# DLRM tower: a seventh table moves from gather to one-hot lookup, with regrouped packs, banks, staging and start-up order

A Trainium2 kernel in raw Bass, reviewed for correctness before it was run.

## The reference

~~~python
import numpy as np
import jax
import jax.numpy as jnp
def _softmax(x, axis=-1):
    return jax.nn.softmax(x, axis=axis)
def _gelu(x):
    return jax.nn.gelu(x, approximate=True)
def _silu(x):
    return jax.nn.silu(x)
def _sigmoid(x):
    return jax.nn.sigmoid(x)
def _layernorm(x, axis=-1, eps=1e-05):
    m = jnp.mean(x, axis=axis, keepdims=True)
    v = jnp.var(x, axis=axis, keepdims=True)
    return (x - m) / jnp.sqrt(v + eps)
def _scatter_add(tgt, idx, src, axis=0):
    return tgt.at[idx].add(src)
def _segment_sum(src, seg, n):
    return jax.ops.segment_sum(src, seg, n)
kernel_name = 'mk_dlrm_tower_d1_rec_r8_a98112'
def setup_inputs(seed: int=0):
    np.random.seed(seed)
    _w = jnp.asarray
    def _rec_inputs():
        import jax
        import jax.numpy as jnp
        _tk = jax.random.key(seed)
        ids = jnp.stack([jax.random.randint(jax.random.fold_in(_tk, 200 + f), (2048,), 0, v, jnp.int32) for f, v in enumerate([1000, 1000, 1000, 1000, 1250, 1250, 125000, 1000, 1000, 1000, 1250, 12500, 1000, 1000, 1250, 12500, 1250, 1000, 1250, 1000, 1250, 12500, 1250, 1000, 1000, 12500])], axis=1)
        tbl_0 = 0.05 * jax.random.normal(jax.random.fold_in(_tk, 500 + 0), (1000, 128), jnp.float32)
        tbl_1 = 0.05 * jax.random.normal(jax.random.fold_in(_tk, 500 + 1), (1000, 128), jnp.float32)
        tbl_2 = 0.05 * jax.random.normal(jax.random.fold_in(_tk, 500 + 2), (1000, 128), jnp.float32)
        tbl_3 = 0.05 * jax.random.normal(jax.random.fold_in(_tk, 500 + 3), (1000, 128), jnp.float32)
        tbl_4 = 0.05 * jax.random.normal(jax.random.fold_in(_tk, 500 + 4), (1250, 128), jnp.float32)
        tbl_5 = 0.05 * jax.random.normal(jax.random.fold_in(_tk, 500 + 5), (1250, 128), jnp.float32)
        tbl_6 = 0.05 * jax.random.normal(jax.random.fold_in(_tk, 500 + 6), (125000, 128), jnp.float32)
        tbl_7 = 0.05 * jax.random.normal(jax.random.fold_in(_tk, 500 + 7), (1000, 128), jnp.float32)
        tbl_8 = 0.05 * jax.random.normal(jax.random.fold_in(_tk, 500 + 8), (1000, 128), jnp.float32)
        tbl_9 = 0.05 * jax.random.normal(jax.random.fold_in(_tk, 500 + 9), (1000, 128), jnp.float32)
        tbl_10 = 0.05 * jax.random.normal(jax.random.fold_in(_tk, 500 + 10), (1250, 128), jnp.float32)
        tbl_11 = 0.05 * jax.random.normal(jax.random.fold_in(_tk, 500 + 11), (12500, 128), jnp.float32)
        tbl_12 = 0.05 * jax.random.normal(jax.random.fold_in(_tk, 500 + 12), (1000, 128), jnp.float32)
        tbl_13 = 0.05 * jax.random.normal(jax.random.fold_in(_tk, 500 + 13), (1000, 128), jnp.float32)
        tbl_14 = 0.05 * jax.random.normal(jax.random.fold_in(_tk, 500 + 14), (1250, 128), jnp.float32)
        tbl_15 = 0.05 * jax.random.normal(jax.random.fold_in(_tk, 500 + 15), (12500, 128), jnp.float32)
        tbl_16 = 0.05 * jax.random.normal(jax.random.fold_in(_tk, 500 + 16), (1250, 128), jnp.float32)
        tbl_17 = 0.05 * jax.random.normal(jax.random.fold_in(_tk, 500 + 17), (1000, 128), jnp.float32)
        tbl_18 = 0.05 * jax.random.normal(jax.random.fold_in(_tk, 500 + 18), (1250, 128), jnp.float32)
        tbl_19 = 0.05 * jax.random.normal(jax.random.fold_in(_tk, 500 + 19), (1000, 128), jnp.float32)
        tbl_20 = 0.05 * jax.random.normal(jax.random.fold_in(_tk, 500 + 20), (1250, 128), jnp.float32)
        tbl_21 = 0.05 * jax.random.normal(jax.random.fold_in(_tk, 500 + 21), (12500, 128), jnp.float32)
        tbl_22 = 0.05 * jax.random.normal(jax.random.fold_in(_tk, 500 + 22), (1250, 128), jnp.float32)
        tbl_23 = 0.05 * jax.random.normal(jax.random.fold_in(_tk, 500 + 23), (1000, 128), jnp.float32)
        tbl_24 = 0.05 * jax.random.normal(jax.random.fold_in(_tk, 500 + 24), (1000, 128), jnp.float32)
        tbl_25 = 0.05 * jax.random.normal(jax.random.fold_in(_tk, 500 + 25), (12500, 128), jnp.float32)
        _rk = jax.random.fold_in(_tk, 7)
        r_dense_features = -0.000520686 + 1.00062 * jax.random.normal(jax.random.fold_in(_rk, 101), (2048, 128), jnp.float32)
        W_top1 = 0.0405887 * jax.random.normal(jax.random.fold_in(_tk, 801), (607, 512), jnp.float32)
        W_top2 = 0.0441942 * jax.random.normal(jax.random.fold_in(_tk, 802), (512, 256), jnp.float32)
        W_top3 = 0.0625 * jax.random.normal(jax.random.fold_in(_tk, 803), (256, 1), jnp.float32)
        b_top1 = jnp.zeros((512,), jnp.float32)
        b_top2 = jnp.zeros((256,), jnp.float32)
        return (r_dense_features, ids, tbl_0, tbl_1, tbl_2, tbl_3, tbl_4, tbl_5, tbl_6, tbl_7, tbl_8, tbl_9, tbl_10, tbl_11, tbl_12, tbl_13, tbl_14, tbl_15, tbl_16, tbl_17, tbl_18, tbl_19, tbl_20, tbl_21, tbl_22, tbl_23, tbl_24, tbl_25, W_top1, b_top1, W_top2, b_top2, W_top3)
    r_dense_features, ids, tbl_0, tbl_1, tbl_2, tbl_3, tbl_4, tbl_5, tbl_6, tbl_7, tbl_8, tbl_9, tbl_10, tbl_11, tbl_12, tbl_13, tbl_14, tbl_15, tbl_16, tbl_17, tbl_18, tbl_19, tbl_20, tbl_21, tbl_22, tbl_23, tbl_24, tbl_25, W_top1, b_top1, W_top2, b_top2, W_top3 = _rec_inputs()
    def _L0_rec_setup():
        import jax, jax.numpy as jnp
        import numpy as np
        B, F, D = (2048, 26, 128)
        key = jax.random.key(seed)
        k1, k2 = jax.random.split(key)
        dense_features = jax.random.normal(k1, (B, D), dtype=jnp.float32)
        sparse_features = jax.random.normal(k2, (B, F, D), dtype=jnp.float32)
        return {'dense_features': dense_features, 'sparse_features': sparse_features}
    _L0_rec_all = _L0_rec_setup()
    _L0_rec_in = {k: v for k, v in _L0_rec_all.items() if k in ()}
    del _L0_rec_all
    return {'r_dense_features': r_dense_features, 'ids': ids, 'tbl_0': tbl_0, 'tbl_1': tbl_1, 'tbl_2': tbl_2, 'tbl_3': tbl_3, 'tbl_4': tbl_4, 'tbl_5': tbl_5, 'tbl_6': tbl_6, 'tbl_7': tbl_7, 'tbl_8': tbl_8, 'tbl_9': tbl_9, 'tbl_10': tbl_10, 'tbl_11': tbl_11, 'tbl_12': tbl_12, 'tbl_13': tbl_13, 'tbl_14': tbl_14, 'tbl_15': tbl_15, 'tbl_16': tbl_16, 'tbl_17': tbl_17, 'tbl_18': tbl_18, 'tbl_19': tbl_19, 'tbl_20': tbl_20, 'tbl_21': tbl_21, 'tbl_22': tbl_22, 'tbl_23': tbl_23, 'tbl_24': tbl_24, 'tbl_25': tbl_25, 'W_top1': W_top1, 'b_top1': b_top1, 'W_top2': W_top2, 'b_top2': b_top2, 'W_top3': W_top3}
def reference(r_dense_features, ids, tbl_0, tbl_1, tbl_2, tbl_3, tbl_4, tbl_5, tbl_6, tbl_7, tbl_8, tbl_9, tbl_10, tbl_11, tbl_12, tbl_13, tbl_14, tbl_15, tbl_16, tbl_17, tbl_18, tbl_19, tbl_20, tbl_21, tbl_22, tbl_23, tbl_24, tbl_25, W_top1, b_top1, W_top2, b_top2, W_top3):
    import jax
    import jax.numpy as jnp
    def _L0_rec_ref(dense_features, sparse_features):
        import jax, jax.numpy as jnp
        import numpy as np
        B, F, D = (2048, 26, 128)
        combined = jnp.concatenate([dense_features[:, None, :], sparse_features], axis=1)
        interactions = jnp.einsum('bfd,bgd->bfg', combined, combined)
        iu0, iu1 = np.triu_indices(F + 1, k=1)
        interactions_flat = interactions[:, iu0, iu1]
        return jnp.concatenate([dense_features, interactions_flat], axis=1)
    e = jnp.stack([tbl_0[ids[:, 0]], tbl_1[ids[:, 1]], tbl_2[ids[:, 2]], tbl_3[ids[:, 3]], tbl_4[ids[:, 4]], tbl_5[ids[:, 5]], tbl_6[ids[:, 6]], tbl_7[ids[:, 7]], tbl_8[ids[:, 8]], tbl_9[ids[:, 9]], tbl_10[ids[:, 10]], tbl_11[ids[:, 11]], tbl_12[ids[:, 12]], tbl_13[ids[:, 13]], tbl_14[ids[:, 14]], tbl_15[ids[:, 15]], tbl_16[ids[:, 16]], tbl_17[ids[:, 17]], tbl_18[ids[:, 18]], tbl_19[ids[:, 19]], tbl_20[ids[:, 20]], tbl_21[ids[:, 21]], tbl_22[ids[:, 22]], tbl_23[ids[:, 23]], tbl_24[ids[:, 24]], tbl_25[ids[:, 25]]], axis=1)
    z = _L0_rec_ref(r_dense_features, e)
    z = z.reshape(z.shape[0], -1)
    h = jnp.concatenate([z, r_dense_features], axis=1)
    h = jnp.maximum(h @ W_top1 + b_top1, 0.0)
    h = jnp.maximum(h @ W_top2 + b_top2, 0.0)
    y = h @ W_top3
    return y
_drawn_inputs = setup_inputs
def setup_inputs(seed=0):
    import zlib
    import numpy as np
    out = dict(_drawn_inputs(seed))
    spreads = {'b_top1': (0.0, 0.1), 'b_top2': (0.0, 0.1)}
    factors = {}
    for name, (base, spread) in spreads.items():
        noise = np.random.default_rng([zlib.crc32(name.encode()), seed]).standard_normal(out[name].shape)
        drawn = base * np.exp(spread * noise) if base else spread * noise
        out[name] = jnp.asarray(drawn.astype(out[name].dtype))
    for name, factor in factors.items():
        out[name] = (out[name] * factor).astype(out[name].dtype)
    return out
~~~

## The kernel before

This version passed the check below.

~~~python
import concourse.bass as bass
from concourse import mybir
from contextlib import ExitStack
P = 128
D = 128
BATCH = 2048
TILES = BATCH // P
TURNS = TILES // 2
SPAN = 2 * P
TABLES = 26
SLOTS = TABLES + 1
LOOKUP_TABLES = [0, 1, 2, 3, 7, 8]
LOOKUPS = len(LOOKUP_TABLES)
LOOKUP_ROWS = 1000
BLOCK = 125
BLOCKS = LOOKUP_ROWS // BLOCK
COUPLES = LOOKUPS // 2
HOTS = 3
GATHER_TABLES = [t for t in range(TABLES) if t not in LOOKUP_TABLES]
GATHERS = len(GATHER_TABLES)
ROW_SLOTS = 1 + GATHERS
PACK = 4
PACKS = -(-ROW_SLOTS // PACK)
QUADS = 4
GROUPS = P // QUADS
HALF = GROUPS // 2
GRAM_COLS = SLOTS - 1
COLS = 7
TERMS = COLS + 1
HIDDEN1, HIDDEN2 = 512, 256
CHUNKS1, CHUNKS2 = HIDDEN1 // P, HIDDEN2 // P
STEPS = CHUNKS1 + CHUNKS2 + 1
WIDTH = 1024
W_ITEMS = ["w1", "w1", "w1", "w1 last", "dense"]
ITEMS = LOOKUPS + len(W_ITEMS)
T_PACKS = [2, 3]
BANK_ORDER = ([("lookup", t) for t in range(HOTS)] + [("pack", 0, k) for k in T_PACKS]
              + [("lookup", t) for t in range(HOTS, LOOKUPS)] + [("pack", 1, k) for k in T_PACKS])
assert len(BANK_ORDER) % 2 == 0 and LOOKUPS == 2 * HOTS
def build(nc, dense, ids, lookup_ids, gather_tables, lookup_tables, w_terms, b1, w2, b2, w3, out):
    fp32, f32r, i32 = mybir.dt.float32, mybir.dt.float32r, mybir.dt.int32
    ACT = mybir.ActivationFunctionType
    ALU = mybir.AluOpType
    with ExitStack() as ctx:
        def sbuf(name, shape, dtype=fp32):
            return ctx.enter_context(nc.sbuf_tensor(name, shape, dtype))
        def psum(name, shape):
            return ctx.enter_context(nc.psum_tensor(name, shape, fp32))
        def sem(name):
            return ctx.enter_context(nc.semaphore(name))
        idx = [sbuf(f"idx{b}", [P, TABLES], i32) for b in range(2)]
        rows = [sbuf(f"rows{b}", [P, ROW_SLOTS, D]) for b in range(2)]
        vecT = sbuf("vecT", [P, SPAN, SLOTS])
        terms_high = sbuf("terms_high", [P, TERMS, SPAN], f32r)
        terms_low = sbuf("terms_low", [P, TERMS, SPAN], f32r)
        h2 = sbuf("h2", [P, CHUNKS2, SPAN])
        y = sbuf("y", [1, SPAN])
        w1_high = sbuf("w1_high", [P, TERMS, HIDDEN1], f32r)
        w1_low = sbuf("w1_low", [P, TERMS, HIDDEN1], f32r)
        w_dense = sbuf("w_dense", [P, HIDDEN1])
        w2s = sbuf("w2s", [P, CHUNKS1, HIDDEN2])
        w3s = sbuf("w3s", [P, CHUNKS2])
        b1s = sbuf("b1s", [P, CHUNKS1])
        b2s = sbuf("b2s", [P, CHUNKS2])
        ident = sbuf("ident", [P, P])
        table_high = [sbuf(f"table_high{t}", [BLOCK, BLOCKS, D], f32r) for t in range(LOOKUPS)]
        table_low = [sbuf(f"table_low{t}", [BLOCK, BLOCKS, D], f32r) for t in range(LOOKUPS)]
        onehot = [sbuf(f"onehot{n}", [BLOCK, BLOCKS, SPAN], f32r) for n in range(HOTS)]
        row_number = sbuf("row_number", [P, BLOCKS])
        lids = sbuf("lids", [LOOKUPS, SPAN], i32)
        lidf = sbuf("lidf", [LOOKUPS, SPAN], f32r)
        pick = sbuf("pick", [LOOKUPS, LOOKUPS, P], f32r)
        stage = [sbuf(f"stage{n}", [P, WIDTH]) for n in range(2)]
        terms = stage[0][:, :].rearrange("p (j s) -> p j s", j=TERMS)
        h1 = stage[1][:, :].rearrange("p (c s) -> p c s", c=CHUNKS1)
        psT = [psum(f"psT{n}", [P, 512]) for n in range(2)]
        psI = [psum(f"psI{n}", [P, 512]) for n in range(2)]
        psG = [psum(f"psG{n}", [P, 512]) for n in range(2)]
        psM = [psum(f"psM{n}", [P, 512]) for n in range(2)]
        idx_in = [sem(f"idx_in{b}") for b in range(2)]
        dense_in = [sem(f"dense_in{b}") for b in range(2)]
        gathered = [sem(f"gathered{b}") for b in range(2)]
        gathering = sem("gathering")
        constants_in = sem("constants_in")
        lids_in = sem("lids_in")
        lids_taken = sem("lids_taken")
        table_in = [sem(f"table_in{t}") for t in range(LOOKUPS)]
        stage_in = [sem(f"stage_in{n}") for n in range(2)]
        ident_zeroed = sem("ident_zeroed")
        ident_ready = sem("ident_ready")
        row_number_ready = sem("row_number_ready")
        pick_ready = sem("pick_ready")
        w_dense_ready = sem("w_dense_ready")
        item_high = sem("item_high")
        item_low = sem("item_low")
        terms_zeroed = sem("terms_zeroed")
        ids_spread = sem("ids_spread")
        onehot_ready = sem("onehot_ready")
        looked_up = sem("looked_up")
        lookup_moved = sem("lookup_moved")
        pack_ready = sem("pack_ready")
        packs_moved = [sem("even_packs_moved"), sem("odd_packs_moved")]
        gram_ready = sem("gram_ready")
        gram_moved = sem("gram_moved")
        terms_high_ready = sem("terms_high_ready")
        terms_low_ready = sem("terms_low_ready")
        mlp_ready = sem("mlp_ready")
        mlp_moved = sem("mlp_moved")
        y_stored = sem("y_stored")
        block = ctx.enter_context(nc.Block())
        def bank(*use):
            if use in BANK_ORDER:
                return psT[BANK_ORDER.index(use) % 2]
            return psG[use[2] % 2]
        def pack_slots(k):
            return min(PACK, ROW_SLOTS - k * PACK)
        def raw_table(t):
            return vecT[0:BLOCK, :, :].rearrange("p s v -> p (s v)")[:, t * WIDTH:(t + 1) * WIDTH]
        def item(n):
            raw = stage[n % 2]
            if n < LOOKUPS:
                flat = "p k d -> p (k d)"
                return (raw_table(n), table_high[n][:, :, :].rearrange(flat),
                        table_low[n][:, :, :].rearrange(flat))
            n -= LOOKUPS
            kind = W_ITEMS[n]
            if kind == "dense":
                return w_dense[:, :], w1_high[:, COLS, :], w1_low[:, COLS, :]
            if kind == "w1 last":
                return raw[:, 0:HIDDEN1], w1_high[:, COLS - 1, :], w1_low[:, COLS - 1, :]
            flat = "p j h -> p (j h)"
            return (raw[:, :], w1_high[:, 2 * n:2 * n + 2, :].rearrange(flat),
                    w1_low[:, 2 * n:2 * n + 2, :].rearrange(flat))
        @block.sync
        def _(sp):
            def load_idx(turn, b):
                sp.dma_start(idx[b][:, :], ids[bass.ds(turn * SPAN + b * P, P), :]).then_inc(idx_in[b], 16)
            def load_dense(turn, b):
                sp.dma_start(rows[b][:, 0, :], dense[bass.ds(turn * SPAN + b * P, P), :]).then_inc(dense_in[b], 16)
            def load_lids(turn):
                sp.dma_start(lids[:, :], lookup_ids[:, bass.ds(turn * SPAN, SPAN)]).then_inc(lids_in, 16)
            load_idx(0, 0)
            load_lids(0)
            load_idx(0, 1)
            load_dense(0, 0)
            load_dense(0, 1)
            for n in range(ITEMS):
                if n >= LOOKUPS + 2:
                    sp.wait_ge(item_low, n - 1)
                if n < LOOKUPS:
                    src = lookup_tables[n].rearrange("(k p) d -> p k d", p=BLOCK)
                    dst = raw_table(n).rearrange("p (k d) -> p k d", k=BLOCKS)
                else:
                    kind = W_ITEMS[n - LOOKUPS]
                    first = COLS if kind == "dense" else 2 * (n - LOOKUPS)
                    count = 1 if kind == "w1 last" else 2
                    src = w_terms[:, first:first + count, :]
                    dst = stage[n % 2][:, 0:count * HIDDEN1].rearrange("p (j h) -> p j h", j=count)
                sp.dma_start(dst, src).then_inc(table_in[n] if n < LOOKUPS else stage_in[n % 2], 16)
                if n == LOOKUPS + 1:
                    sp.wait_ge(lids_taken, 1)
                    load_lids(1)
            def loads(turn, more):
                for b in range(2):
                    sp.wait_ge(gathered[b], turn * (16 * GATHERS))
                    load_idx(turn, b)
                    sp.wait_ge(pack_ready, turn * (2 * PACKS) - (1 - b) * PACKS)
                    load_dense(turn, b)
                    if b == 0 and more:
                        sp.wait_ge(lids_taken, turn + 1)
                        load_lids(turn + 1)
            with sp.Fori(1, TURNS - 1) as turn:
                loads(turn, True)
            loads(TURNS - 1, False)
        @block.gpsimd
        def _(pool):
            def gather(b):
                for s, t in enumerate(gather_tables):
                    f = GATHER_TABLES[s]
                    pool.indirect_dma_start(
                        out=rows[b][:, 1 + s, :], out_offset=None, in_=t,
                        in_offset=bass.IndirectOffsetOnAxis(ap=idx[b][:, f:f + 1], axis=0),
                    ).then_inc(gathered[b], 16)
            pool.memset(ident[:, :], 0.0).then_inc(ident_zeroed, 1)
            pool.iota(row_number[:, :], pattern=[[BLOCK, BLOCKS]], base=0, channel_multiplier=1,
                      allow_small_or_imprecise_dtypes=True).then_inc(row_number_ready, 1)
            pool.wait_ge(ident_zeroed, 1)
            pool.affine_select(out=ident[:, :], in_=ident[:, :], compare_op=ALU.not_equal, fill=1.0,
                               base=0, pattern=[[-1, P]], channel_multiplier=1).then_inc(ident_ready, 1)
            pool.wait_ge(idx_in[0], 16)
            gather(0)
            pool.wait_ge(idx_in[1], 16)
            gather(1)
            with pool.Fori(1, TURNS) as turn:
                for b in range(2):
                    pool.wait_ge(idx_in[b], turn * 16 + 16)
                    pool.wait_ge(pack_ready, turn * (2 * PACKS) - (1 - b) * PACKS)
                    pool.sem_inc(gathering, 1)
                    gather(b)
        @block.tensor
        def _(pe):
            def spread_ids(turn, q, first=False):
                if q == 2:
                    pe.wait_ge(onehot_ready, turn * LOOKUPS + 2)
                elif not first:
                    pe.wait_ge(onehot_ready, turn * LOOKUPS)
                for n in range(2):
                    last = pe.matmul(psI[q % 2][:, n * SPAN:(n + 1) * SPAN], pick[:, 2 * q + n, :],
                                     lidf[:, :], start=True, stop=True)
                last.then_inc(ids_spread, 1)
            def wait_packs(turn, b, n):
                each = PACKS // 2
                pe.wait_ge(packs_moved[(n - 1) % 2], turn * (2 * each) + b * each + (n + 1) // 2)
            def bank_empty(turn, *use, first=False):
                if use not in BANK_ORDER:
                    b, k = use[1:]
                    if k >= PACK:
                        wait_packs(turn, b, k - PACK + 1)
                    elif b == 1 or not first:
                        pe.wait_ge(gram_moved, turn * 4 + 2 * b - 1 + k % 2)
                    return
                at = BANK_ORDER.index(use) - 2
                if at >= 0:
                    before = BANK_ORDER[at]
                    if before[0] == "lookup":
                        pe.wait_ge(lookup_moved, turn * LOOKUPS + before[1] + 1)
                    else:
                        wait_packs(turn, before[1], before[2] + 1)
            def look_up(turn, t, first=False):
                bank_empty(turn, "lookup", t)
                if first:
                    pe.wait_ge(item_low, t + 1)
                pe.wait_ge(onehot_ready, turn * LOOKUPS + t + 1)
                o = bank("lookup", t)[:, 0:SPAN]
                for k in range(BLOCKS):
                    hot = onehot[t % HOTS][:, k, :]
                    pe.matmul(o, table_high[t][:, k, :], hot, start=k == 0, stop=False)
                    last = pe.matmul(o, table_low[t][:, k, :], hot, start=False, stop=k == BLOCKS - 1)
                last.then_inc(looked_up, 1)
            def transpose(turn, b, first=False):
                pe.wait_ge(gathered[b], turn * (16 * GATHERS) + 16 * GATHERS)
                pe.wait_ge(dense_in[b], turn * 16 + 16)
                for k in range(PACKS):
                    bank_empty(turn, "pack", b, k, first=first)
                    for s in range(pack_slots(k)):
                        last = pe.transpose(bank("pack", b, k)[:, s * P:(s + 1) * P],
                                            rows[b][:, k * PACK + s, :], ident[:, :])
                    last.then_inc(pack_ready, 1)
            def gram(turn, b, half):
                if half == 0:
                    wait_packs(turn, b, PACKS - 1)
                    wait_packs(turn, b, PACKS)
                    pe.wait_ge(lookup_moved, turn * LOOKUPS + LOOKUPS)
                for g in range(HALF):
                    for s in range(QUADS):
                        at = b * P + GROUPS * s + HALF * half + g
                        last = pe.matmul(
                            psG[half][32 * s:32 * s + SLOTS, g * GRAM_COLS:(g + 1) * GRAM_COLS],
                            vecT[:, at, :], vecT[:, at, 1:SLOTS], start=True, stop=True)
                last.then_inc(gram_ready, 1)
            def layer1(m, c):
                if c == 0:
                    pe.wait_ge(terms_high_ready, m * 2 + 2)
                if c >= 2:
                    pe.wait_ge(mlp_moved, m * STEPS + c - 1)
                w = slice(c * P, (c + 1) * P)
                o = psM[c % 2][:, 0:SPAN]
                for j in range(TERMS):
                    pe.matmul(o, w1_high[:, j, w], terms_high[:, j, :], start=j == 0, stop=False)
                    pe.matmul(o, w1_low[:, j, w], terms_high[:, j, :], start=False, stop=False)
                if c == 0:
                    pe.wait_ge(terms_low_ready, m * 2 + 2)
                for j in range(TERMS):
                    last = pe.matmul(o, w1_high[:, j, w], terms_low[:, j, :], start=False, stop=j == TERMS - 1)
                last.then_inc(mlp_ready, 1)
            def layer2(m, c):
                pe.wait_ge(mlp_moved, m * STEPS + CHUNKS1)
                for k in range(CHUNKS1):
                    last = pe.matmul(psM[c % 2][:, 0:SPAN], w2s[:, k, c * P:(c + 1) * P], h1[:, k, :],
                                     start=k == 0, stop=k == CHUNKS1 - 1)
                last.then_inc(mlp_ready, 1)
            def layer3(m):
                pe.wait_ge(mlp_moved, m * STEPS + CHUNKS1 + CHUNKS2)
                for k in range(CHUNKS2):
                    last = pe.matmul(psM[0][0:1, 0:SPAN], w3s[:, k:k + 1], h2[:, k, :],
                                     start=k == 0, stop=k == CHUNKS2 - 1)
                last.then_inc(mlp_ready, 1)
            pe.wait_ge(pick_ready, 1)
            pe.wait_ge(lids_taken, 1)
            for q in range(COUPLES):
                spread_ids(0, q, True)
            for t in range(HOTS):
                look_up(0, t, True)
            pe.wait_ge(ident_ready, 1)
            transpose(0, 0, True)
            for t in range(HOTS, LOOKUPS):
                look_up(0, t, True)
            pe.wait_ge(lids_taken, 2)
            spread_ids(1, 0)
            spread_ids(1, 1)
            gram(0, 0, 0)
            gram(0, 0, 1)
            transpose(0, 1)
            gram(0, 1, 0)
            gram(0, 1, 1)
            spread_ids(1, 2)
            pe.wait_ge(item_low, ITEMS)
            pe.wait_ge(constants_in, 16 * 4)
            def turn_up_to_packs(turn, more):
                for t in range(HOTS):
                    look_up(turn, t)
                transpose(turn, 0)
                look_up(turn, 3)
                layer1(turn - 1, 0)
                look_up(turn, 4)
                layer1(turn - 1, 1)
                look_up(turn, 5)
                if more:
                    pe.wait_ge(lids_taken, turn + 2)
                    spread_ids(turn + 1, 0)
                    spread_ids(turn + 1, 1)
                gram(turn, 0, 0)
                layer1(turn - 1, 2)
                gram(turn, 0, 1)
                layer1(turn - 1, 3)
                transpose(turn, 1)
            with pe.Fori(1, TURNS - 1) as turn:
                turn_up_to_packs(turn, True)
                layer2(turn - 1, 0)
                spread_ids(turn + 1, 2)
                gram(turn, 1, 0)
                layer2(turn - 1, 1)
                gram(turn, 1, 1)
                layer3(turn - 1)
            last_turn = TURNS - 1
            turn_up_to_packs(last_turn, False)
            gram(last_turn, 1, 0)
            gram(last_turn, 1, 1)
            for m in range(last_turn - 1, last_turn + 1):
                if m == last_turn:
                    pe.wait_ge(mlp_moved, m * STEPS)
                    for c in range(CHUNKS1):
                        layer1(m, c)
                for c in range(CHUNKS2):
                    layer2(m, c)
                layer3(m)
        @block.vector
        def _(dve):
            def pack(turn, b, first=False):
                if not first:
                    dve.wait_ge(gram_moved, turn * 4 - 2 + 2 * b)
                for k in range(0, PACKS, 2):
                    n = pack_slots(k)
                    dve.wait_ge(pack_ready, turn * (2 * PACKS) + b * PACKS + k + 1)
                    dve.tensor_copy(vecT[:, b * P:(b + 1) * P, k * PACK:k * PACK + n],
                                    bank("pack", b, k)[:, 0:n * P].rearrange("d (s p) -> d p s", s=n))\
                       .then_inc(packs_moved[0], 1)
            def make_onehot(turn, t, first=False):
                dve.wait_ge(ids_spread, turn * COUPLES + t // 2 + 1)
                if not first:
                    dve.wait_ge(looked_up, turn * LOOKUPS + t - HOTS + 1)
                for k in range(BLOCKS):
                    last = dve.tensor_scalar(onehot[t % HOTS][:, k, :],
                                             psI[(t // 2) % 2][0:BLOCK, (t % 2) * SPAN:(t % 2 + 1) * SPAN],
                                             row_number[0:BLOCK, k:k + 1], None, ALU.is_equal)
                last.then_inc(onehot_ready, 1)
            def low_item(n):
                raw, high, low = item(n)
                if n >= LOOKUPS and W_ITEMS[n - LOOKUPS] == "dense":
                    both = stage[n % 2]
                    dve.wait_ge(stage_in[n % 2], 16 * ((n - LOOKUPS) // 2 + 1))
                    dve.tensor_tensor(w_dense[:, :], both[:, 0:HIDDEN1], both[:, HIDDEN1:2 * HIDDEN1],
                                      ALU.add).then_inc(w_dense_ready, 1)
                dve.wait_ge(item_high, n + 1)
                dve.tensor_tensor(low, raw, high.bitcast(fp32), ALU.subtract).then_inc(item_low, 1)
            def low_terms(tile, b):
                dve.wait_ge(terms_high_ready, tile + 1)
                at = slice(b * P, (b + 1) * P)
                dve.tensor_tensor(terms_low[:, :, at], terms, terms_high[:, :, at].bitcast(fp32),
                                  ALU.subtract).then_inc(terms_low_ready, 1)
            dve.wait_ge(ident_ready, 1)
            dve.tensor_copy(pick[:, :, :],
                            ident[0:LOOKUPS, 0:LOOKUPS].unsqueeze(2).to_broadcast([LOOKUPS, LOOKUPS, P]))\
               .then_inc(pick_ready, 1)
            dve.wait_ge(row_number_ready, 1)
            for t in range(HOTS):
                make_onehot(0, t, True)
                low_item(t)
            for t in range(HOTS, LOOKUPS):
                low_item(t)
            for n in range(LOOKUPS, LOOKUPS + 2):
                low_item(n)
            make_onehot(0, HOTS)
            pack(0, 0, True)
            for t in range(HOTS + 1, LOOKUPS):
                make_onehot(0, t)
            for n in range(LOOKUPS + 2, ITEMS):
                low_item(n)
            dve.wait_ge(item_low, ITEMS)
            dve.memset(terms, 0.0).then_inc(terms_zeroed, 1)
            make_onehot(1, 0)
            make_onehot(1, 1)
            pack(0, 1, True)
            low_terms(0, 0)
            make_onehot(1, 2)
            def one_turn(turn, more):
                make_onehot(turn, 3)
                pack(turn, 0)
                low_terms(turn * 2 - 1, 1)
                make_onehot(turn, 4)
                make_onehot(turn, 5)
                if more:
                    make_onehot(turn + 1, 0)
                    make_onehot(turn + 1, 1)
                pack(turn, 1)
                low_terms(turn * 2, 0)
            with dve.Fori(1, TURNS - 1) as turn:
                one_turn(turn, True)
                make_onehot(turn + 1, 2)
            one_turn(TURNS - 1, False)
            low_terms(TURNS * 2 - 1, 1)
        @block.scalar
        def _(act):
            def take_lids(turn, first=False):
                act.wait_ge(lids_in, turn * 16 + 16)
                if not first:
                    act.wait_ge(ids_spread, turn * COUPLES)
                act.activation(lidf[:, :], lids[:, :], ACT.Copy).then_inc(lids_taken, 1)
            def high_item(n):
                raw, high, _ = item(n)
                if n >= LOOKUPS and W_ITEMS[n - LOOKUPS] == "dense":
                    act.wait_ge(w_dense_ready, 1)
                elif n < LOOKUPS:
                    act.wait_ge(table_in[n], 16)
                else:
                    act.wait_ge(stage_in[n % 2], 16 * ((n - LOOKUPS) // 2 + 1))
                act.activation(high, raw, ACT.Copy).then_inc(item_high, 1)
            def move_lookup(turn, t):
                act.wait_ge(looked_up, turn * LOOKUPS + t + 1)
                act.activation(vecT[:, :, ROW_SLOTS + t], bank("lookup", t)[:, 0:SPAN], ACT.Copy)\
                   .then_inc(lookup_moved, 1)
            def pack(turn, b):
                for k in range(1, PACKS, 2):
                    n = pack_slots(k)
                    act.wait_ge(pack_ready, turn * (2 * PACKS) + b * PACKS + k + 1)
                    act.activation(vecT[:, b * P:(b + 1) * P, k * PACK:k * PACK + n],
                                   bank("pack", b, k)[:, 0:n * P].rearrange("d (s p) -> d p s", s=n), ACT.Copy)\
                       .then_inc(packs_moved[1], 1)
            def spread(turn, b, half, first=False):
                if half == 0 and not first:
                    act.wait_ge(terms_low_ready, turn * 2 + b)
                act.wait_ge(gram_ready, turn * 4 + 2 * b + half + 1)
                if half == 0:
                    act.activation(terms[:, COLS, :], vecT[:, b * P:(b + 1) * P, 0], ACT.Copy)
                for r in range(QUADS):
                    n = min(COLS, GRAM_COLS - COLS * r)
                    for s in range(QUADS):
                        at = GROUPS * s + HALF * half
                        last = act.activation(
                            terms[32 * r:32 * r + SLOTS, 0:n, at:at + HALF],
                            psG[half][32 * s:32 * s + SLOTS, 0:HALF * GRAM_COLS]
                            .rearrange("f (g v) -> f v g", v=GRAM_COLS)[:, COLS * r:COLS * r + n, :], ACT.Copy)
                last.then_inc(gram_moved, 1)
            def high_terms(turn, b, first=False):
                act.wait_ge(gram_moved, turn * 4 + 2 * b + 2)
                if not first:
                    act.wait_ge(mlp_ready, (turn - 1) * STEPS + CHUNKS1)
                act.activation(terms_high[:, :, b * P:(b + 1) * P], terms, ACT.Copy).then_inc(terms_high_ready, 1)
            def relu1(m, c):
                act.wait_ge(mlp_ready, m * STEPS + c + 1)
                act.activation(h1[:, c, :], psM[c % 2][:, 0:SPAN], ACT.Relu, bias=b1s[:, c:c + 1])\
                   .then_inc(mlp_moved, 1)
            def relu2(m, c):
                act.wait_ge(mlp_ready, m * STEPS + CHUNKS1 + c + 1)
                act.activation(h2[:, c, :], psM[c % 2][:, 0:SPAN], ACT.Relu, bias=b2s[:, c:c + 1])\
                   .then_inc(mlp_moved, 1)
            def store_y(m):
                act.wait_ge(mlp_ready, m * STEPS + STEPS)
                act.wait_ge(y_stored, m * 16 + 16)
                act.activation(y[:, :], psM[0][0:1, 0:SPAN], ACT.Copy).then_inc(mlp_moved, 1)
                act.wait_ge(mlp_moved, m * STEPS + STEPS)
                act.dma_start(out[:, bass.ds(m * SPAN, SPAN)], y[:, :]).then_inc(y_stored, 16)
            act.sem_inc(y_stored, 16)
            act.dma_start(w3s[:, :], w3).then_inc(constants_in, 16)
            act.dma_start(b1s[:, :], b1).then_inc(constants_in, 16)
            act.dma_start(b2s[:, :], b2).then_inc(constants_in, 16)
            act.dma_start(w2s[:, :, :], w2.rearrange("(k p) n -> p k n", p=P)).then_inc(constants_in, 16)
            take_lids(0, True)
            for n in range(LOOKUPS):
                high_item(n)
            take_lids(1)
            for n in range(LOOKUPS, LOOKUPS + 2):
                high_item(n)
            act.wait_ge(item_low, LOOKUPS)
            for t in range(HOTS):
                move_lookup(0, t)
            pack(0, 0)
            for t in range(HOTS, LOOKUPS):
                move_lookup(0, t)
            for n in range(LOOKUPS + 2, ITEMS):
                high_item(n)
            act.wait_ge(constants_in, 16 * 4)
            act.wait_ge(terms_zeroed, 1)
            spread(0, 0, 0, True)
            spread(0, 0, 1)
            high_terms(0, 0, True)
            pack(0, 1)
            spread(0, 1, 0)
            spread(0, 1, 1)
            high_terms(0, 1, True)
            def turn_up_to_packs(turn, more):
                pack(turn, 0)
                if more:
                    take_lids(turn + 1)
                move_lookup(turn, 3)
                relu1(turn - 1, 0)
                move_lookup(turn, 4)
                relu1(turn - 1, 1)
                move_lookup(turn, 5)
                spread(turn, 0, 0)
                relu1(turn - 1, 2)
                spread(turn, 0, 1)
                relu1(turn - 1, 3)
                high_terms(turn, 0)
                pack(turn, 1)
            for t in range(HOTS):
                move_lookup(1, t)
            with act.Fori(1, TURNS - 1) as turn:
                turn_up_to_packs(turn, True)
                relu2(turn - 1, 0)
                spread(turn, 1, 0)
                relu2(turn - 1, 1)
                spread(turn, 1, 1)
                high_terms(turn, 1)
                move_lookup(turn + 1, 0)
                store_y(turn - 1)
                for t in range(1, HOTS):
                    move_lookup(turn + 1, t)
            last_turn = TURNS - 1
            turn_up_to_packs(last_turn, False)
            spread(last_turn, 1, 0)
            spread(last_turn, 1, 1)
            high_terms(last_turn, 1)
            for m in range(last_turn - 1, last_turn + 1):
                if m == last_turn:
                    for c in range(CHUNKS1):
                        relu1(m, c)
                for c in range(CHUNKS2):
                    relu2(m, c)
                store_y(m)
            act.wait_ge(y_stored, 16 * (TURNS + 1))
def kernel(**inputs):
    import numpy as np
    import concourse.bacc as bacc
    from concourse.bass_utils import run_bass_kernel_spmd
    nc = bacc.Bacc("TRN2", target_bir_lowering=False, num_devices=1)
    arrays = {}
    def give(name, a):
        a = np.ascontiguousarray(a)
        arrays[name] = a
        return nc.dram_tensor(name, a.shape, mybir.dt.from_np(a.dtype), kind="ExternalInput").ap()
    vector_of_slot = [0] + [1 + t for t in GATHER_TABLES + LOOKUP_TABLES]
    w1 = np.asarray(inputs["W_top1"])
    n_pairs = SLOTS * (SLOTS - 1) // 2
    row_of_pair = {}
    for f in range(SLOTS):
        for g in range(f + 1, SLOTS):
            row_of_pair[f, g] = D + len(row_of_pair)
    w_terms = np.zeros((P, COLS + 2, HIDDEN1), w1.dtype)
    for f in range(SLOTS):
        for g in range(f + 1, SLOTS):
            r, j = divmod(g - 1, COLS)
            u, v = sorted((vector_of_slot[f], vector_of_slot[g]))
            w_terms[32 * r + f, j] = w1[row_of_pair[u, v]]
    w_terms[:, COLS] = w1[:D]
    w_terms[:, COLS + 1] = w1[D + n_pairs:]
    ids = np.asarray(inputs["ids"])
    out = nc.dram_tensor("y_out", (1, BATCH), mybir.dt.float32, kind="ExternalOutput").ap()
    build(nc,
          give("dense", inputs["r_dense_features"]), give("ids", ids),
          give("lookup_ids", ids[:, LOOKUP_TABLES].T),
          [give(f"tbl_{t}", inputs[f"tbl_{t}"]) for t in GATHER_TABLES],
          [give(f"tbl_{t}", inputs[f"tbl_{t}"]) for t in LOOKUP_TABLES],
          give("w_terms", w_terms),
          give("b1", np.asarray(inputs["b_top1"]).reshape(CHUNKS1, P).T),
          give("w2", inputs["W_top2"]),
          give("b2", np.asarray(inputs["b_top2"]).reshape(CHUNKS2, P).T),
          give("w3", np.asarray(inputs["W_top3"]).reshape(CHUNKS2, P).T),
          out)
    r = run_bass_kernel_spmd(nc, [arrays], core_ids=[0])
    return r.results[0]["y_out"].reshape(BATCH, 1)
~~~

## The change

Table 9 also has 1000 rows, so the change looks it up by one-hot matmul instead of gathering it. That leaves 19 gathers per tile and five full packs instead of six. The raw seventh table no longer fits in `vecT`, so it passes through the two stage buffers ahead of the weights, counted from `IN_VECT`. One-hot buffers, id-spread couples, PSUM bank order and pack counts are generalised to an odd number of lookups, and the second load and conversion of lookup ids move later in the start-up.

~~~diff
--- before.py
+++ after.py
@@ -8,15 +8,18 @@
 TURNS = TILES // 2
 SPAN = 2 * P
 TABLES = 26
 SLOTS = TABLES + 1
-LOOKUP_TABLES = [0, 1, 2, 3, 7, 8]
+LOOKUP_TABLES = [0, 1, 2, 3, 7, 8, 9]
 LOOKUPS = len(LOOKUP_TABLES)
 LOOKUP_ROWS = 1000
 BLOCK = 125
 BLOCKS = LOOKUP_ROWS // BLOCK
-COUPLES = LOOKUPS // 2
+COUPLES = -(-LOOKUPS // 2)
 HOTS = 3
+HOT_PLACE = [t % HOTS for t in range(LOOKUPS)]
+HOT_BEFORE = [(1, max(u for u in range(LOOKUPS) if HOT_PLACE[u] == t)) for t in range(HOTS)]
+HOT_BEFORE += [(0, t - HOTS) for t in range(HOTS, LOOKUPS)]
 GATHER_TABLES = [t for t in range(TABLES) if t not in LOOKUP_TABLES]
 GATHERS = len(GATHER_TABLES)
 ROW_SLOTS = 1 + GATHERS
 PACK = 4
@@ -30,14 +33,15 @@
 HIDDEN1, HIDDEN2 = 512, 256
 CHUNKS1, CHUNKS2 = HIDDEN1 // P, HIDDEN2 // P
 STEPS = CHUNKS1 + CHUNKS2 + 1
 WIDTH = 1024
+IN_VECT = 6
 W_ITEMS = ["w1", "w1", "w1", "w1 last", "dense"]
 ITEMS = LOOKUPS + len(W_ITEMS)
-T_PACKS = [2, 3]
-BANK_ORDER = ([("lookup", t) for t in range(HOTS)] + [("pack", 0, k) for k in T_PACKS]
-              + [("lookup", t) for t in range(HOTS, LOOKUPS)] + [("pack", 1, k) for k in T_PACKS])
-assert len(BANK_ORDER) % 2 == 0 and LOOKUPS == 2 * HOTS
+T_PACKS = [[2, 3], [2, 3, 4]]
+BANK_ORDER = ([("lookup", t) for t in range(HOTS)] + [("pack", 0, k) for k in T_PACKS[0]]
+              + [("lookup", t) for t in range(HOTS, LOOKUPS)] + [("pack", 1, k) for k in T_PACKS[1]])
+assert len(BANK_ORDER) % 2 == 0 and COUPLES % 2 == 0
 def build(nc, dense, ids, lookup_ids, gather_tables, lookup_tables, w_terms, b1, w2, b2, w3, out):
     fp32, f32r, i32 = mybir.dt.float32, mybir.dt.float32r, mybir.dt.int32
     ACT = mybir.ActivationFunctionType
     ALU = mybir.AluOpType
@@ -83,9 +87,9 @@
         gathering = sem("gathering")
         constants_in = sem("constants_in")
         lids_in = sem("lids_in")
         lids_taken = sem("lids_taken")
-        table_in = [sem(f"table_in{t}") for t in range(LOOKUPS)]
+        table_in = [sem(f"table_in{t}") for t in range(IN_VECT)]
         stage_in = [sem(f"stage_in{n}") for n in range(2)]
         ident_zeroed = sem("ident_zeroed")
         ident_ready = sem("ident_ready")
         row_number_ready = sem("row_number_ready")
@@ -119,9 +123,9 @@
         def item(n):
             raw = stage[n % 2]
             if n < LOOKUPS:
                 flat = "p k d -> p (k d)"
-                return (raw_table(n), table_high[n][:, :, :].rearrange(flat),
+                return (raw_table(n) if n < IN_VECT else raw[0:BLOCK, :], table_high[n][:, :, :].rearrange(flat),
                         table_low[n][:, :, :].rearrange(flat))
             n -= LOOKUPS
             kind = W_ITEMS[n]
             if kind == "dense":
@@ -144,21 +148,21 @@
             load_idx(0, 1)
             load_dense(0, 0)
             load_dense(0, 1)
             for n in range(ITEMS):
-                if n >= LOOKUPS + 2:
+                if n >= IN_VECT + 2:
                     sp.wait_ge(item_low, n - 1)
                 if n < LOOKUPS:
                     src = lookup_tables[n].rearrange("(k p) d -> p k d", p=BLOCK)
-                    dst = raw_table(n).rearrange("p (k d) -> p k d", k=BLOCKS)
+                    dst = item(n)[0].rearrange("p (k d) -> p k d", k=BLOCKS)
                 else:
                     kind = W_ITEMS[n - LOOKUPS]
                     first = COLS if kind == "dense" else 2 * (n - LOOKUPS)
                     count = 1 if kind == "w1 last" else 2
                     src = w_terms[:, first:first + count, :]
                     dst = stage[n % 2][:, 0:count * HIDDEN1].rearrange("p (j h) -> p j h", j=count)
-                sp.dma_start(dst, src).then_inc(table_in[n] if n < LOOKUPS else stage_in[n % 2], 16)
-                if n == LOOKUPS + 1:
+                sp.dma_start(dst, src).then_inc(table_in[n] if n < IN_VECT else stage_in[n % 2], 16)
+                if n == ITEMS - 1:
                     sp.wait_ge(lids_taken, 1)
                     load_lids(1)
             def loads(turn, more):
                 for b in range(2):
@@ -199,19 +203,20 @@
                     gather(b)
         @block.tensor
         def _(pe):
             def spread_ids(turn, q, first=False):
-                if q == 2:
-                    pe.wait_ge(onehot_ready, turn * LOOKUPS + 2)
+                if q >= 2:
+                    pe.wait_ge(onehot_ready, turn * LOOKUPS + 2 * (q - 1))
                 elif not first:
-                    pe.wait_ge(onehot_ready, turn * LOOKUPS)
-                for n in range(2):
+                    pe.wait_ge(onehot_ready, turn * LOOKUPS - (LOOKUPS - 2 * (COUPLES - 1) if q == 0 else 0))
+                for n in range(min(2, LOOKUPS - 2 * q)):
                     last = pe.matmul(psI[q % 2][:, n * SPAN:(n + 1) * SPAN], pick[:, 2 * q + n, :],
                                      lidf[:, :], start=True, stop=True)
                 last.then_inc(ids_spread, 1)
             def wait_packs(turn, b, n):
-                each = PACKS // 2
-                pe.wait_ge(packs_moved[(n - 1) % 2], turn * (2 * each) + b * each + (n + 1) // 2)
+                odd = (n - 1) % 2
+                each = PACKS // 2 if odd else -(-PACKS // 2)
+                pe.wait_ge(packs_moved[odd], turn * (2 * each) + b * each + (n + 1) // 2)
             def bank_empty(turn, *use, first=False):
                 if use not in BANK_ORDER:
                     b, k = use[1:]
                     if k >= PACK:
@@ -232,9 +237,9 @@
                     pe.wait_ge(item_low, t + 1)
                 pe.wait_ge(onehot_ready, turn * LOOKUPS + t + 1)
                 o = bank("lookup", t)[:, 0:SPAN]
                 for k in range(BLOCKS):
-                    hot = onehot[t % HOTS][:, k, :]
+                    hot = onehot[HOT_PLACE[t]][:, k, :]
                     pe.matmul(o, table_high[t][:, k, :], hot, start=k == 0, stop=False)
                     last = pe.matmul(o, table_low[t][:, k, :], hot, start=False, stop=k == BLOCKS - 1)
                 last.then_inc(looked_up, 1)
             def transpose(turn, b, first=False):
@@ -286,16 +291,18 @@
                                      start=k == 0, stop=k == CHUNKS2 - 1)
                 last.then_inc(mlp_ready, 1)
             pe.wait_ge(pick_ready, 1)
             pe.wait_ge(lids_taken, 1)
-            for q in range(COUPLES):
+            for q in range(COUPLES - 1):
                 spread_ids(0, q, True)
             for t in range(HOTS):
                 look_up(0, t, True)
             pe.wait_ge(ident_ready, 1)
             transpose(0, 0, True)
             for t in range(HOTS, LOOKUPS):
                 look_up(0, t, True)
+                if t == HOTS:
+                    spread_ids(0, COUPLES - 1)
             pe.wait_ge(lids_taken, 2)
             spread_ids(1, 0)
             spread_ids(1, 1)
             gram(0, 0, 0)
@@ -310,12 +317,14 @@
                 for t in range(HOTS):
                     look_up(turn, t)
                 transpose(turn, 0)
                 look_up(turn, 3)
+                spread_ids(turn, 3)
                 layer1(turn - 1, 0)
                 look_up(turn, 4)
                 layer1(turn - 1, 1)
                 look_up(turn, 5)
+                look_up(turn, 6)
                 if more:
                     pe.wait_ge(lids_taken, turn + 2)
                     spread_ids(turn + 1, 0)
                     spread_ids(turn + 1, 1)
@@ -357,19 +366,20 @@
                        .then_inc(packs_moved[0], 1)
             def make_onehot(turn, t, first=False):
                 dve.wait_ge(ids_spread, turn * COUPLES + t // 2 + 1)
                 if not first:
-                    dve.wait_ge(looked_up, turn * LOOKUPS + t - HOTS + 1)
+                    back, before = HOT_BEFORE[t]
+                    dve.wait_ge(looked_up, turn * LOOKUPS - back * LOOKUPS + before + 1)
                 for k in range(BLOCKS):
-                    last = dve.tensor_scalar(onehot[t % HOTS][:, k, :],
+                    last = dve.tensor_scalar(onehot[HOT_PLACE[t]][:, k, :],
                                              psI[(t // 2) % 2][0:BLOCK, (t % 2) * SPAN:(t % 2 + 1) * SPAN],
                                              row_number[0:BLOCK, k:k + 1], None, ALU.is_equal)
                 last.then_inc(onehot_ready, 1)
             def low_item(n):
                 raw, high, low = item(n)
                 if n >= LOOKUPS and W_ITEMS[n - LOOKUPS] == "dense":
                     both = stage[n % 2]
-                    dve.wait_ge(stage_in[n % 2], 16 * ((n - LOOKUPS) // 2 + 1))
+                    dve.wait_ge(stage_in[n % 2], 16 * ((n - IN_VECT) // 2 + 1))
                     dve.tensor_tensor(w_dense[:, :], both[:, 0:HIDDEN1], both[:, HIDDEN1:2 * HIDDEN1],
                                       ALU.add).then_inc(w_dense_ready, 1)
                 dve.wait_ge(item_high, n + 1)
                 dve.tensor_tensor(low, raw, high.bitcast(fp32), ALU.subtract).then_inc(item_low, 1)
@@ -387,15 +397,14 @@
                 make_onehot(0, t, True)
                 low_item(t)
             for t in range(HOTS, LOOKUPS):
                 low_item(t)
-            for n in range(LOOKUPS, LOOKUPS + 2):
-                low_item(n)
+            low_item(LOOKUPS)
             make_onehot(0, HOTS)
             pack(0, 0, True)
             for t in range(HOTS + 1, LOOKUPS):
                 make_onehot(0, t)
-            for n in range(LOOKUPS + 2, ITEMS):
+            for n in range(LOOKUPS + 1, ITEMS):
                 low_item(n)
             dve.wait_ge(item_low, ITEMS)
             dve.memset(terms, 0.0).then_inc(terms_zeroed, 1)
             make_onehot(1, 0)
@@ -408,8 +417,9 @@
                 pack(turn, 0)
                 low_terms(turn * 2 - 1, 1)
                 make_onehot(turn, 4)
                 make_onehot(turn, 5)
+                make_onehot(turn, 6)
                 if more:
                     make_onehot(turn + 1, 0)
                     make_onehot(turn + 1, 1)
                 pack(turn, 1)
@@ -429,12 +439,12 @@
             def high_item(n):
                 raw, high, _ = item(n)
                 if n >= LOOKUPS and W_ITEMS[n - LOOKUPS] == "dense":
                     act.wait_ge(w_dense_ready, 1)
-                elif n < LOOKUPS:
+                elif n < IN_VECT:
                     act.wait_ge(table_in[n], 16)
                 else:
-                    act.wait_ge(stage_in[n % 2], 16 * ((n - LOOKUPS) // 2 + 1))
+                    act.wait_ge(stage_in[n % 2], 16 * ((n - IN_VECT) // 2 + 1))
                 act.activation(high, raw, ACT.Copy).then_inc(item_high, 1)
             def move_lookup(turn, t):
                 act.wait_ge(looked_up, turn * LOOKUPS + t + 1)
                 act.activation(vecT[:, :, ROW_SLOTS + t], bank("lookup", t)[:, 0:SPAN], ACT.Copy)\
@@ -485,20 +495,19 @@
             act.dma_start(b1s[:, :], b1).then_inc(constants_in, 16)
             act.dma_start(b2s[:, :], b2).then_inc(constants_in, 16)
             act.dma_start(w2s[:, :, :], w2.rearrange("(k p) n -> p k n", p=P)).then_inc(constants_in, 16)
             take_lids(0, True)
-            for n in range(LOOKUPS):
+            for n in range(LOOKUPS + 1):
                 high_item(n)
-            take_lids(1)
-            for n in range(LOOKUPS, LOOKUPS + 2):
-                high_item(n)
-            act.wait_ge(item_low, LOOKUPS)
+            act.wait_ge(item_low, IN_VECT)
             for t in range(HOTS):
                 move_lookup(0, t)
             pack(0, 0)
             for t in range(HOTS, LOOKUPS):
                 move_lookup(0, t)
-            for n in range(LOOKUPS + 2, ITEMS):
+                if t == HOTS:
+                    take_lids(1)
+            for n in range(LOOKUPS + 1, ITEMS):
                 high_item(n)
             act.wait_ge(constants_in, 16 * 4)
             act.wait_ge(terms_zeroed, 1)
             spread(0, 0, 0, True)
@@ -509,15 +518,16 @@
             spread(0, 1, 1)
             high_terms(0, 1, True)
             def turn_up_to_packs(turn, more):
                 pack(turn, 0)
+                move_lookup(turn, 3)
+                relu1(turn - 1, 0)
                 if more:
                     take_lids(turn + 1)
-                move_lookup(turn, 3)
-                relu1(turn - 1, 0)
                 move_lookup(turn, 4)
                 relu1(turn - 1, 1)
                 move_lookup(turn, 5)
+                move_lookup(turn, 6)
                 spread(turn, 0, 0)
                 relu1(turn - 1, 2)
                 spread(turn, 0, 1)
                 relu1(turn - 1, 3)
~~~

## The check

The check is the build for the chip, then a run in the instruction-level simulator with its race detector on. The run must end, and the outputs must be finite and agree with the reference within bounds. The ways it can end:

A. it passes
B. a data race: two accesses to the same memory (SBUF, PSUM or DRAM) that nothing orders, a PSUM bank conflict among them
C. a semaphore race: a wait that different increments can meet, or an increment or clear that is not ordered with a wait and can change what the wait sees
D. deadlock or hang: instructions wait on each other for ever, whether the build finds the cycle, the simulator stops, or the run times out
E. NaN or inf turns up in an output or on the way
F. wrong values: finite, but they differ from the reference by more than the check allows
G. a read of memory that was never written or still holds another tile's data, or an access out of bounds
H. the build refuses the kernel: no space, an operand or instruction that the hardware rules do not allow, or a check of the builder such as low-precision accumulation
I. the chip stops the program with an error

## The review, before the run

Constants after the change: LOOKUPS 7, COUPLES 4, GATHERS 19, ROW_SLOTS 20, PACKS 5, ITEMS 12, IN_VECT 6.

**Checked and found safe**
- SBUF: the buffers sum to about 203,000 bytes per partition. The Trainium skill's SBUF page gives about 208 KiB usable, so they fit.
- Raw tables: six of WIDTH 1024 fit in the 6912 columns of `vecT`. The seventh uses `stage[0][0:BLOCK]`.
- Stage reuse: items 6, 8 and 10 use `stage[0]`; items 7, 9 and 11 use `stage[1]`. The `stage_in` waits of 16, 32 and 48 match. Each reload waits `item_low >= n - 1`, so the previous user is done.
- `psT`: BANK_ORDER has 12 entries and alternates. Each use waits for the one two places before it. Across turns, `gram` has already waited for all packs.
- `packs_moved`: three even and two odd increments per tile match `each` in `wait_packs`.
- `psI`: q=2 waits for 2 one-hots and q=3 for 4. Next-turn q=0 waits for all but one (t=6 is in `psI[1]`), and q=1 waits for all.
- One-hot reuse: HOT_BEFORE is (1,6), (1,4), (1,5), (0,0) to (0,3), which is right for places 0,1,2,0,1,2,0.
- Steady state: `take_lids(turn + 1)` follows `relu1(turn - 1, 0)`, and PE issues `spread_ids(turn, 3)` before that layer. The wait on `ids_spread` can be met.
- Values: table 9 has 1000 rows, and `vector_of_slot` follows the new lists. The arithmetic is unchanged.

**Least trusted: the start-up order of `load_lids(1)` and `take_lids(1)`**

SP now issues the second id load only under `if n == ITEMS - 1`, that is at n=11. Before that it runs `sp.wait_ge(item_low, n - 1)`: 7 at n=8, 8 at n=9, 9 at n=10 and 10 at n=11. So `load_lids(1)` needs `item_low` to reach 10, meaning items 0 to 9 are split.

ACT runs `high_item` only for `range(LOOKUPS + 1)`, items 0 to 7, so `item_high` is 8. It then does `move_lookup(0, 0..2)`, `pack(0, 0)` and `move_lookup(0, 3)`. At `if t == HOTS` it enters `take_lids(1)`, whose first wait is `act.wait_ge(lids_in, turn * 16 + 16)`, that is 32. Only `load_lids(0)` has run, so `lids_in` is 16. `high_item(8)` stands after this point in ACT's stream.

The engines stop as follows:
- ACT waits for `lids_in >= 32`, which needs SP to pass n=11.
- SP stands at n=10 on `item_low >= 9`, which needs `low_item(8)`.
- DVE has made one-hots 0 to 6 and waits in `low_item(8)` on `item_high >= 9`, which needs ACT's `high_item(8)`.
- PE stands in `look_up(0, 6)`: its bank last held lookup 4, so it waits for `lookup_moved >= 5`. The value is 4, since `move_lookup(0, 4)` follows `take_lids(1)`.
- Pool finishes its first two gathers and waits for `idx_in[0] >= 32`, which SP has not reached.

The cycle is ACT → SP → DVE → ACT. It depends on no timing: every wait sits in an in-order stream, and no other instruction increments these semaphores. In the old order, `load_lids(1)` came at n=7, before any `item_low` wait, so ACT's conversion could always be fed. Issuing it at n=7 or earlier would break the cycle, since its own condition, `lids_taken >= 1`, is met early.

Nothing before the stall looks racy. The `vecT` writes by ACT wait for `item_low >= IN_VECT`. The operand forms are those of the passing version, so a build refusal is unlikely.

A 2%, B 2%, C 1%, D 91%, E 0.5%, F 1%, G 0.5%, H 2%, I 0%.

Forecast: D

## The result

The version deadlocked.

~~~text
DeadlockException: Deadlock detected!
simulate(): machine quiescent with 11 timeline(s) still parked — deadlock:
  core 0 I-2270: parked on SemWait { wait: SyncWait { sync_type: semaphore, id: 123, ant_name: Some("item_high"), wait_mode: sem_ge_imm, wait_value: Some(9), wait_reg: None }, receive_overhead_ns: 7 }
  core 0 I-2272: parked on DeviceAcquire { device: Engine { engine: DVE, component: WAIT_STAGE }, role: OTHER, parts: DeviceParts { mask: 65535, mode: 0 } }
  core 0 I-2274: parked on DeviceAcquire { device: Engine { engine: DVE, component: WAIT_STAGE }, role: OTHER, parts: DeviceParts { mask: 65535, mode: 0 } }
  core 0 I-2276: parked on DeviceAcquire { device: Engine { engine: DVE, component: WAIT_STAGE }, role: OTHER, parts: DeviceParts { mask: 65535, mode: 0 } }
  core 0 I-2278: parked on DeviceAcquire { device: Engine { engine: DVE, component: WAIT_STAGE }, role: OTHER, parts: DeviceParts { mask: 65535, mode: 0 } }
  core 0 I-2280: parked on DeviceAcquire { device: Engine { engine: DVE, component: WAIT_STAGE }, role: OTHER, parts: DeviceParts { mask: 65535, mode: 0 } }
  core 0 I-2282: parked on DeviceAcquire { device: Engine { engine: DVE, component: WAIT_STAGE }, role: OTHER, parts: DeviceParts { mask: 65535, mode: 0 } }
  core 0 I-2565: parked on SemWait { wait: SyncWait { sync_type: semaphore, id: 108, ant_name: Some("lids_in"), wait_mode: sem_ge_imm, wait_value: Some(32), wait_reg: None }, receive_overhead_ns: 4 }
  core 0 I-3024: parked on SemWait { wait: SyncWait { sync_type: semaphore, id: 100, ant_name: Some("idx_in0"), wait_mode: sem_ge_reg, wait_value: None, wait_reg: Some("Pool_tmp_263") }, receive_overhead_ns: 8 }
  core 0 I-544: parked on SemWait { wait: SyncWait { sync_type: semaphore, id: 129, ant_name: Some("lookup_moved"), wait_mode: sem_ge_imm, wait_value: Some(5), wait_reg: None }, receive_overhead_ns: 12 }
  core 0 I-70: parked on SemWait { wait: SyncWait { sync_type: semaphore, id: 124, ant_name: Some("item_low"), wait_mode: sem_ge_imm, wait_value: Some(9), wait_reg: None }, receive_overhead_ns: 0 }
  Core 0: DVE waits for ACT, ACT waits for SP, SP waits for DVE.
  The program has branches, so an instruction said to be still to come may never run.
  Core 0: DVE is stuck at I-2270 (TensorTensor, kernel.py:385): item_high (Sem123) is 8 and must be >= 9. ACT I-2574 (Activation, kernel.py:447) would add 1, but comes 5 instructions after I-2565, where ACT is stuck; 3 more instructions would add to it.
[cut]
~~~

## The repair

A later version passed the same check. Against the failing version:

~~~diff
--- before.py
+++ after.py
@@ -161,7 +161,7 @@
                     src = w_terms[:, first:first + count, :]
                     dst = stage[n % 2][:, 0:count * HIDDEN1].rearrange("p (j h) -> p j h", j=count)
                 sp.dma_start(dst, src).then_inc(table_in[n] if n < IN_VECT else stage_in[n % 2], 16)
-                if n == ITEMS - 1:
+                if n == IN_VECT + 1:
                     sp.wait_ge(lids_taken, 1)
                     load_lids(1)
             def loads(turn, more):
~~~

## Why

SP's start-up loop issues the loads for items 0 to 11, because ITEMS is now 7 + 5 = 12. The second load of lookup ids stands in that loop under `if n == ITEMS - 1:`, so it comes after the load of item 11. Every trip from n=8 on begins with `sp.wait_ge(item_low, n - 1)`, which needs 7 at n=8, 8 at n=9, 9 at n=10 and 10 at n=11. `load_lids(1)` therefore cannot be issued until items 0 to 9 have been split.

The code order in the three streams is this.

- **ACT:** `high_item` for items 0 to 7, then `move_lookup(0, 0..2)`, `pack(0, 0)`, `move_lookup(0, 3)` and `take_lids(1)`. `move_lookup(0, 4..6)` and the remaining `high_item` calls, from item 8, come after it.
- **DVE:** one-hots 0 to 2 of turn 0 among `low_item` for items 0 to 7, then one-hots 3 to 6 with `pack(0, 0)` after one-hot 3, then `low_item` for items 8 to 11.
- **SP:** the loads of items 0 to 9, then the wait at n=10, then the load of item 10, the wait at n=11 and the load of item 11. `load_lids(1)` comes after that.

In `take_lids(1)`, ACT's first wait is `act.wait_ge(lids_in, turn * 16 + 16)`, which is 32. Only `load_lids(0)` has run, so ACT parks there as I-2565. `high_item(8)` stands after that point, so `item_high` stays at 8.

DVE reaches `low_item(8)` and parks on `item_high` >= 9, which is I-2270. The tool confirms the value of 8 and says that ACT's increment comes after I-2565. With `item_low` left at 8, SP passes n=9 and parks at n=10 on `item_low` >= 9, which is I-70. `load_lids(1)` is still ahead of it. The ring is ACT on SP, SP on DVE, DVE on ACT, as the message states.

The other parked instructions follow from the ring. I-544 is PE in `look_up(0, 6)`. Its bank was last used by lookup 4, so it needs `lookup_moved` >= 5, and `move_lookup(0, 4)` comes after `take_lids(1)`. I-3024 is Pool at its `idx_in[0]` wait, whose increment comes from SP's later `loads`. The six DVE entries at WAIT_STAGE are queued behind I-2270.

The repair replaces the condition with `if n == IN_VECT + 1:`, which is n=7. No `item_low` wait stands before that point, since the waits start at `n >= IN_VECT + 2`. The one wait left before the load is `sp.wait_ge(lids_taken, 1)`. `take_lids(0)` meets it near the head of ACT's stream, and that needs only `load_lids(0)`.

With `lids_in` at 32, ACT's next wait in `take_lids(1)` is `ids_spread` >= 4. PE meets that with `spread_ids(0, COUPLES - 1)` after `look_up(0, 3)`, which does not depend on `take_lids(1)`. ACT then goes on to `high_item(8)`.

This cures the fault, because the dependency itself is gone. It is the only line changed, and that version passed. The new bank order, pack counts, one-hot places, staging of the seventh table and the place of `take_lids(1)` all stayed as they were, so none of them is wrong by this check.

By the same counts, n=8 or n=9 would also have broken the ring, because `item_low` reaches 8 without `take_lids(1)` (not run). Leaving the load where it was and moving `take_lids(1)` after the remaining `high_item` calls was not run either.

## On a chip

The chip would very likely hang here too and time out, since the ring lies in the order of the instructions and no timing can open it. This rests on the code and on the Trainium skill's page "Debugging Trainium Hangs", which names an unsatisfiable set of semaphore waits as a cause of kernel hangs; no chip run is shown.

## The review in hindsight

The review named the fault and chose the right letter. The deciding step was putting numbers on SP's wait at each trip ("7 at n=8, 8 at n=9, 9 at n=10 and 10 at n=11") and setting them beside ACT's count of eight `high_item` calls before `take_lids(1)`. That showed that the load ACT waits for sits behind a count (`item_low`) which DVE cannot raise far enough until ACT's later instructions have run.

It then gave the stopping point of every engine, and the message matches each one. ACT is at `lids_in` 32, SP at `item_low` 9, DVE at `item_high` 9, PE at `lookup_moved` 5 and Pool at `idx_in[0]`.

The remedy it offered, issuing the load at n=7, is the repair that passed. It said "n=7 or earlier"; by its own counts n=8 and n=9 would break the ring as well (not run), so that bound is narrower than it needs to be. This does not touch the finding.

## What to carry to other kernels

When a load is moved later in one engine's stream, list every wait that now stands before it and follow each to the instruction that meets it, and on through the waits that stand before that instruction in its own engine's stream. If the chain reaches an instruction that comes, in its engine's stream, after the wait for the moved load, and nothing else can meet the waits on the chain, the program is a ring whatever the timing. Put numbers on start-up loops whose waits grow with the trip, such as `item_low >= n - 1`, and compare the largest that stands before the moved load with what the other engines can reach before the wait for that load.
